# A change to a kernel

A Trainium2 kernel in raw Bass. Each change is traced through the code before it is run; then its result is given, and at the end why.

## The inputs

From the reference program:

~~~python
kernel_name = 'mk_seq_postln_d1_jaxref_r4_8f460c'
~~~

The reference program's inputs, by name, type and shape:

~~~text
L0_attn_x: float32 [1, 4096, 256]
L0_attn_Wd_q_w: float32 [256, 128]
L0_attn_Wd_q_b: float32 [128]
L0_attn_Wu_q_w: float32 [128, 256]
L0_attn_Wu_q_b: float32 [256]
L0_attn_Wq_r_w: float32 [128, 256]
L0_attn_Wq_r_b: float32 [256]
L0_attn_Wk_r_w: float32 [256, 256]
L0_attn_Wk_r_b: float32 [256]
L0_attn_Wd_kv_w: float32 [256, 128]
L0_attn_Wd_kv_b: float32 [128]
L0_attn_Wu_k_w: float32 [128, 256]
L0_attn_Wu_k_b: float32 [256]
L0_attn_Wu_v_w: float32 [128, 256]
L0_attn_Wu_v_b: float32 [256]
L0_attn_Wo_w: float32 [256, 256]
L0_attn_Wo_b: float32 [256]
L0_ffn_weight_int8: int8 [256, 256]
L0_ffn_weight_scale: float32 [256, 1]
L0_ffn_bias: float32 [256]
~~~

## The kernel

This version passes the check below. Parts that the changes do not touch are left out, as marked.

~~~python
import numpy as np
import concourse.bass as bass
from concourse import mybir
from contextlib import ExitStack
S = 4096
D = 256
DQ = 128
H = 16
HD = D // H
EPS = 1e-5
SCALE = 1.0 / float(np.sqrt(np.float32(H + DQ + DQ)))
CH = 512
NCH = S // CH
HALF = S // 2
TH = HALF // 128
NT = 2 * H
PAIRS = NT // 2
KT = S // 128
QB = HALF // CH
BATCHES1 = ((TH, 22), (22, 28), (28, KT))
BATCHES2 = ((0, 12), (12, 22), (22, KT))
UPPER = KT // 2
BY_VECTOR = (15, 30, 31)
FIRST_BY_VECTOR = (15,)
SLOTS, SLOT = 3, 2
D_BANK, OT = 6, 7
RING = 24
def by_vector(t):
    return BY_VECTOR if t else FIRST_BY_VECTOR
def head_blocks(t):
    low, high = ([kt for kt in half if kt not in by_vector(t)] for half in (range(UPPER), range(UPPER, KT)))
    both = min(len(low), len(high))
    blocks = [b for n in range(both) for j in range(QB) for b in ((low[n], j), (high[n], j))]
    return blocks + [(kt, j) for kt in low[both:] + high[both:] for j in range(QB)]
HEAD_BLOCKS = [head_blocks(t) for t in range(NT)]
GROUPS = [(t, blocks[n:n + SLOT]) for t, blocks in enumerate(HEAD_BLOCKS) for n in range(0, len(blocks), SLOT)]
STEPS_ALL = len(GROUPS)
HEAD_STEP = [next(g for g, (of, _) in enumerate(GROUPS) if of == t) for t in range(NT)] + [STEPS_ALL]
TILES = [(t, kt) for t in range(NT) for kt in by_vector(t)]
CYCLES = len(TILES)
PLACE = {(t, kt, j): (g * SLOT + k) % RING for g, (t, blocks) in enumerate(GROUPS) for k, (kt, j) in enumerate(blocks)}
PERIOD = (HEAD_STEP[2] - HEAD_STEP[1]) / len(BY_VECTOR)
SPREAD, BLOCK_PHASE, VALUE_PHASE = 0.9, 1, 0
HEAD_GAP = 6
COPY_EARLY = 3
START = 0
def block_step(n):
    c, j = divmod(n, QB)
    s = START + int(c * PERIOD + j * PERIOD * SPREAD / QB)
    while s % SLOTS != BLOCK_PHASE:
        s += 1
    return s
BLOCK_STEP = [min(block_step(n), STEPS_ALL - 1) for n in range(QB * CYCLES)]
assert BLOCK_STEP == sorted(BLOCK_STEP)
def make_values():
    at = [[] for _ in range(STEPS_ALL + 1)]
    step = 0
    for t in range(NT):
        first = HEAD_STEP[t]
        ready = [(first + n // SLOT, kt) for n, (kt, j) in enumerate(HEAD_BLOCKS[t]) if j == QB - 1]
        for kt in by_vector(t):
            last = QB * TILES.index((t, kt)) + 2 * QB - 1
            done = BLOCK_STEP[last] + 5 if last < len(BLOCK_STEP) else STEPS_ALL
            ready.append((max(done, first + HEAD_GAP + 6), kt))
        step = max(step, first + HEAD_GAP)
        for g, kt in sorted(ready):
            step = max(step, g)
            while step < STEPS_ALL and (step % SLOTS != VALUE_PHASE or len(at[step]) == 2):
                step += 1
            at[min(step, STEPS_ALL)].append((t, kt))
        step += 1
    return at
VALUES = make_values()
VALUE_ORDER = [v for at in VALUES for v in at]
assert [t for t, _ in VALUE_ORDER] == [t for t in range(NT) for _ in range(KT)]
VALUE_COUNT = {v: n + 1 for n, v in enumerate(VALUE_ORDER)}
VALUES_END = [max(s for s, at in enumerate(VALUES) if any(of == t for of, _ in at)) for t in range(NT)]
def ring_need(g):
    before = g - RING // SLOT
    return max(VALUE_COUNT[GROUPS[before][0], kt] for kt, _ in GROUPS[before][1]) if before >= 0 else 0
VALUES_FIRST = [min(s for s, at in enumerate(VALUES) if any(of == t for of, _ in at)) for t in range(NT)]
COPY_AFTER = {max(n for n, s in enumerate(BLOCK_STEP) if s <= VALUES_FIRST[t + 1] - COPY_EARLY): t for t in range(NT - 1)}
assert len(COPY_AFTER) == NT - 1
HK = 3 * HD
PROJECT_CYCLE = next(c for c in range(CYCLES) if BLOCK_STEP[QB * c + QB - 1] >= HEAD_STEP[TH + 1])
PROJECT_STEP = {BLOCK_STEP[QB * (PROJECT_CYCLE + n) + QB - 1] + 4: n for n in range(TH)}
STATS_BLOCK = QB * (PROJECT_CYCLE + TH)
NORM_BLOCK = STATS_BLOCK + TH + 12
assert len(PROJECT_STEP) == TH and NORM_BLOCK + TH + 8 < QB * CYCLES
KR = 6 * HD
KM = KR + 3
K_SCALE = 2.0 ** 6
Q_SCALE = float(np.float32(SCALE / np.log(2.0) * 2.0 ** 8))
UNIT = 2.0 ** 14
EXP_SCALE = float(np.float32(np.log(2.0) / UNIT))
SHIFT_K = -(2.0 ** 7)
LOWEST = -126.0 * UNIT
TO_BITS = 2.0 ** 23 / UNIT
LEAD = 0.013534166053898067
POLY = [float(np.float32(c / LEAD)) for c in
        (0.50996422, 0.31201605, 0.16661336, -0.0021252)]
V_SCALE = float(np.float32(LEAD / 2))
THETA = (np.float32(10000.0) ** (np.float32(-2.0) * np.arange(D // 2, dtype=np.float32))
         / np.float32(D // 2)).astype(np.float32)
TURNED = 32
assert not THETA[TURNED // 2:].any()
FRACTION = 0.55
SUM_LOW = 2.0 ** -88
SUM_HIGH = 2.0 ** 90
SHIFT_MOST = 126.0 / (1.0 - FRACTION) * FRACTION * UNIT / -SHIFT_K
SQUARE_MOST = 6.0e4 ** 2
MAGIC = 1.5 * 2.0 ** 23
W_DQ, W_DKV, W_KR, W_UK, W_QR, W_UQ, W_UV, W_O, W_END = np.cumsum(
    [0, 2 * DQ, 2 * DQ, 2 * D, D, D, D, D, 2 * D]).tolist()
B_DQ, B_DKV, B_KR, B_UK, B_QR, B_UQ, B_UV, B_END = 0, 1, 2, 4, 6, 8, 10, 12
def build(nc, xT_d, x_d, w_d, bias_d, rows_d, tab_d, sel_d, ident_d, w8_d, out_d,
# ... lines 117 to 120 left out
    int32 = mybir.dt.int32
    ALU = mybir.AluOpType
    ACT = mybir.ActivationFunctionType
    AX = mybir.AxisListType.X
    ds = bass.ds
    ctx = ExitStack()
    with ctx:
        def sb(name, shape, dt):
            return ctx.enter_context(nc.sbuf_tensor(name, shape, dt))
        def sem(name):
            return ctx.enter_context(nc.semaphore(name))
        def dram(name, shape, dt):
            return nc.dram_tensor(name, shape, dt).ap()
# ... lines 134 to 171 left out
        pool_a = sb("parts_or_sums", [128, 4 * 3 * CH], fp32)
# ... lines 173 to 175 left out
        o_raw, turned, row_inv = (pool_a[:, n * CH:(n + 1) * CH] for n in range(3))
# ... lines 177 to 194 left out
        arena = sb("arena", [128, 30 * 1024], fp32)
        def cut(at, shape, dt=fp32):
            n = int(np.prod(shape)) // (2 if dt in (bf16, fp16) else 1)
            a = arena[:, at:at + n]
            if dt != fp32:
                a = a.bitcast(dt)
            if len(shape) == 2:
                a = a.rearrange("p (a b) -> p a b", b=shape[1])
            return a
        K1 = 1024
        C = {n: [cut((2 * m + p) * K1, (2, CH)) for p in range(2)] for m, n in enumerate("kq")}
        A = {n: [cut(4 * K1 + (2 * m + p) * CH, (CH,)) for p in range(2)] for m, n in enumerate("kq")}
        B = {n: [cut(6 * K1 + (2 * m + p) * CH, (CH,))[0:TURNED, :] for p in range(2)] for m, n in enumerate("kq")}
# ... lines 208 to 210 left out
        sq = {n: cut((13 + 4 * m) * K1, (2, S), bf16) for m, n in enumerate("kq")}
        shift_row = cut(21 * K1, (HALF,), fp16)[0:1, :]
        V = arena[:, 22 * K1:30 * K1].rearrange("p (h t r) -> p h t r", h=H, r=HD)
        P = arena[:, 0:RING * CH]
        bits = arena[:, 12 * K1:14 * K1]
        mantissa = arena[:, 14 * K1:16 * K1]
        power = arena[:, 16 * K1:18 * K1]
        poly = [arena[:, (18 + 2 * p) * K1:(20 + 2 * p) * K1] for p in range(2)]
        Y = cut(22 * K1, (KT, D))
# ... lines 220 to 222 left out
        Z = [ctkv[:, :].rearrange("p (t n) -> p t n", n=D), cut(4 * K1, (TH, D))]
# ... lines 224 to 229 left out
        def heads_out(half, k, at, n, rows=slice(0, 128)):
            if half == 0:
                return ctkv[rows, k * HALF + at:k * HALF + at + n]
            return (bits, mantissa)[k][rows, at:at + n]
        PS = ctx.enter_context(nc.psum_tensor("PS", [128, 8 * CH], fp32))
        def bank(b, n=1):
            return PS[:, b * CH:(b + n) * CH]
        s_w = sem("first_weights_in")
# ... lines 238 to 254 left out
        s_m = sem("shifts_out")
# ... lines 256 to 319 left out
        fast, full = Attention("a_"), Attention("f_")
        b_qk = sem("block_scores")
        b_bits = sem("block_bits")
# ... lines 323 to 325 left out
        p_proj = sem("first_tiles_projected")
        p_added = sem("first_residuals_added")
        p_rs = sem("first_inverse_deviations")
        PV0, QK0, NORM0 = 2 * KT, 2, 14
        NSTEP = 7
        EV0, ST0, RP0 = 8, 16, 12
        GRP = 8
        STEPS = 8
        ROPE = 6
        E0 = EV0 + GRP * NCH
        VALUE_BANKS = [4, 5, 6, 7, 4, 5, 6, 7, 0, 1, 2, 3, 4, 5, 6, 7]
        def load_stack(sp, s, t, par):
            h = t % H
            for half in range(2):
                low = 64 * half
                for at, first, n in ((0, 0, 2), (2, 0, 1)):
                    sp.dma_start(Kst[par][low + HD * at:low + HD * (at + n), :],
                                 k_rows[first:first + n, ds(h, 1), :, half * HALF:(half + 1) * HALF]
                                 .rearrange("a h r c -> (a h) r c")).then_inc(s, 16)
                for at, first, n in ((0, 0, 1), (1, 0, 2)):
                    sp.dma_start(Qst[par][low + HD * at:low + HD * (at + n), :],
                                 q_rows[first:first + n, ds(t, 1), :, :]
                                 .rearrange("a h r c -> (a h) r c")).then_inc(s, 16)
        def load_shift(sp, s, t, par):
            for half in range(2):
                sp.dma_start(Qst[par][64 * half + HK:64 * half + HK + 1, :], m_rows[ds(t, 1), :]).then_inc(s, 16)
        STACK_INC = 10 * 16
        NOT_FIRST = [kt for kt in BY_VECTOR if kt not in FIRST_BY_VECTOR]
        assert NOT_FIRST == list(range(KT - len(NOT_FIRST), KT))
        ONES_ALL = 3 + len(by_vector(0)) + len(by_vector(1)) + 1
        def load_values(sp, s, t, par):
            sp.dma_start(Vh[par][:, :, 0:HD],
                         v_dram[ds(t % H, 1), :, :].rearrange("a p (t r) -> (a p) t r", r=HD)).then_inc(s, 16)
        def load_thirds(sp, s, t):
            h = t % H
            def head_rows(src, at, first, n, copies):
                part = src[first:first + n, ds(at, 1), :, :].rearrange("a h r c -> (a h) r c")
                return part if n == copies else part.broadcast_to([copies, HD, part.shape[2]])
            first = 0
            for n in (3, 2, 1):
                sp.dma_start(K3[HD * first:HD * (first + n), :], head_rows(k3_rows, h, 0, n, n)).then_inc(s, 16)
                sp.dma_start(Q3[HD * first:HD * (first + n), :], head_rows(q3_rows, t, 3 - n, 1, n)).then_inc(s, 16)
                first += n
        def store_head(sp, a, t, count, par):
            sp.wait_ge(a.norm, NORM0 + NSTEP * count + 5)
            for j in range(QB):
                sp.dma_start(o_rows[ds(t, 1), :, j * CH:(j + 1) * CH].rearrange("a r c -> (a r) c"),
                             o_norm[par][32 * j:32 * j + HD, :]).then_inc(a.out[par], 16)
        def attention_sync(sp, a, first, end):
            for t in range(first, end):
                par = t % 2
                sp.wait_ge(a.qk, QK0 + HEAD_STEP[t + 1])
                load_stack(sp, a.stack[par], t + 2, par)
                load_shift(sp, a.stack[par], t + 2, par)
                store_head(sp, a, t, t, par)
                load_values(sp, a.vh[par], t + 2, par)
        def load_heads(sp, a, half, parts):
            for par in range(2):
                sp.wait_ge(a.out[par], 1 + 16 * QB * (PAIRS // 2 if half == 0 else PAIRS - 1))
            for k, rows in parts:
                sp.dma_start(heads_out(half, k, 0, HALF, rows),
                             o_dram[half, k * 128 + rows.start:k * 128 + rows.stop, :]).then_inc(a.heads[half], 16)
        EVERY, MOST = slice(0, 128), slice(0, 128 - 2 * HD)
        def last_heads(sp, a):
            for par in range(2):
                first = 128 - (2 - par) * HD
                sp.wait_ge(a.norm, NORM0 + NSTEP * (NT - 2 + par) + 5)
                for j in range(QB):
                    sp.dma_start(heads_out(1, 1, j * CH, CH, slice(first, first + HD)),
                                 o_norm[par][32 * j:32 * j + HD, :]).then_inc(a.last, 16)
        def attention_tensor(pe, a):
            def score_block(out, par, kt, j):
                low = 64 * (kt // UPPER)
                at = kt % UPPER * 128
                return nc.tensor.matmul(out, Kst[par][low:low + HK + 1, at:at + 128],
                                        Qst[par][low:low + HK + 1, j * CH:(j + 1) * CH], start=True, stop=True)
            def scores(g):
                t, blocks = GROUPS[g]
                if g == HEAD_STEP[t]:
                    pe.wait_ge(a.stack[t % 2], STACK_INC * (t // 2 + 1))
                for k, (kt, j) in enumerate(blocks):
                    last = score_block(bank(g % SLOTS * SLOT + k), t % 2, kt, j)
                last.then_inc(a.qk, 1)
            def block(n):
                c, j = divmod(n, QB)
                t, kt = TILES[c]
                if j == 0 and kt == by_vector(t)[0]:
                    pe.wait_ge(a.stack[t % 2], STACK_INC * (t // 2 + 1))
                if j == 0 and PROJECT_CYCLE < c <= PROJECT_CYCLE + TH:
                    pe.wait_ge(p_added, c - PROJECT_CYCLE)
                if n:
                    pe.wait_ge(b_bits, n)
                score_block(bank(D_BANK), t % 2, kt, j).then_inc(b_qk, 1)
            def values(t, kt):
                first, last_kt = VALUE_ORDER[KT * t][1], VALUE_ORDER[KT * t + KT - 1][1]
                if kt == first:
                    pe.wait_ge(a.vh[t % 2], 16 * (t // 2 + 1))
                    if t:
                        pe.wait_ge(a.norm, NORM0 + NSTEP * (t - 1) + 1)
                    if t == 2:
                        pe.wait_ge(s_ones, ONES_ALL)
                vector = kt in by_vector(t)
                if vector:
                    c = TILES.index((t, kt))
                    pe.wait_ge(b_exp, c + 1)
                for j in range(QB):
                    at = None if vector else PLACE[t, kt, j]
                    moving = poly[c % 2][:, j * CH:(j + 1) * CH] if vector else P[:, at * CH:(at + 1) * CH]
                    last = nc.tensor.matmul(PS[32 * j:32 * j + 32, OT * CH:(OT + 1) * CH],
                                            Vh[t % 2][:, kt, :], moving, start=kt == first, stop=kt == last_kt)
                last.then_inc(a.pv, 1)
            def project_first(n):
                if n == 0:
                    pe.wait_ge(a.heads[0], 16 * 2)
                    pe.wait_ge(a.yb, KT)
                pe.wait_ge(b_bits, QB * (PROJECT_CYCLE + n + 1))
                project_tile(n, PS[:, D_BANK * CH:D_BANK * CH + D]).then_inc(p_proj, 1)
            bias_out()
            for g in range(SLOTS):
                scores(g)
# ... lines 446 to 457 left out
        def bias_out():
            for k in range(2):
                last = nc.tensor.matmul(PS[:, OT * CH:OT * CH + D], bv_wide[:, k, :],
                                        w[:, W_O + k * D:W_O + (k + 1) * D], start=k == 0, stop=k == 1)
            last.then_inc(s_bo, 1)
        def project_tile(t, out, cs=(0, 1), starts=True, stops=True):
            for c in cs:
                last = nc.tensor.matmul(out, heads_out(t // TH, c, t % TH * 128, 128),
                                        w[:, W_O + c * D:W_O + (c + 1) * D], start=c == 0 and starts, stop=c == 1 and stops)
            return last
        PROJECT = (5, 6, 7)
        def project_half(pe, a, half):
            pe.wait_ge(a.heads[half], 16 * 2)
            for g in range(TH // 2):
                n = TH // 2 * half + g
                if g >= len(PROJECT):
                    pe.wait_ge(a.added, n - len(PROJECT) + 1)
                for k in range(2):
                    at = PROJECT[g % len(PROJECT)] * CH + k * D
                    last = project_tile(2 * n + k, PS[:, at:at + D])
                last.then_inc(a.proj, 1)
            pe.wait_ge(a.added, TH // 2 * (half + 1))
        def serial_attention_tensor(pe, a):
            with pe.Fori(0, NT) as t:
                pe.wait_ge(a.stack[0], 7 * 16 * (t + 1))
                pe.wait_ge(a.vh[0], 16 * (t + 1))
                for kt in range(KT):
# ... lines 485 to 497 left out
        def serial_attention_scalar(act, a):
            with act.Fori(0, NT) as t:
                for kt in range(KT):
                    act.wait_ge(a.qk, QK0 + KT * t + kt + 1)
                    act.wait_ge(a.pv, PV0 + KT * t + kt)
                    nc.scalar.activation(P3, bank(0, QB), ACT.Exp, scale=EXP_SCALE,
                                         bias=small[:, 8 + (kt in BY_VECTOR):9 + (kt in BY_VECTOR)]).then_inc(a.exp, 1)
        def serial_attention_vector(dve, a):
            with dve.Fori(0, NT // 2) as i:
                for par in range(2):
                    norm(dve, a, 2 * i + par, i, par)
        def serial_attention_sync(sp, a):
            def one(t, par):
                sp.wait_ge(a.qk, QK0 + KT * t)
                load_thirds(sp, a.stack[0], t)
                sp.dma_start(Q3[KR:KM, :],
                             m3_rows[:, ds(t, 1), :].rearrange("a b c -> a (b c)")).then_inc(a.stack[0], 16)
                sp.wait_ge(a.pv, PV0 + KT * t)
                load_values(sp, a.vh[0], t, 0)
                store_head(sp, a, t, t, par)
# ... lines 518 to 526 left out
        def add_tiles(dve, a, n, b):
            y2 = Y[:, 2 * n:2 * n + 2, :]
            dve.wait_ge(a.proj, n + 1)
            nc.vector.tensor_tensor(y2, bank(b).rearrange("p (a b) -> p a b", a=2), y2, ALU.add).then_inc(a.added, 1)
        def add_half(dve, a, half):
            for g in range(TH // 2):
                add_tiles(dve, a, TH // 2 * half + g, PROJECT[g % len(PROJECT)])
        def tile_stats(s, n):
            for t in (2 * n, 2 * n + 1):
                nc.vector.bn_stats(bn[:, t, :], Y[:, t, :]).then_inc(s, 1)
        def tile_moments(s, n):
            for t in (2 * n, 2 * n + 1):
                nc.vector.bn_aggr(mv[:, t, :], bn[:, t, :]).then_inc(s, 1)
        def stats(dve, a, tiles):
            for t in tiles:
                nc.vector.bn_stats(bn[:, t, :], Y[:, t, :]).then_inc(a.bn, 1)
            dve.wait_ge(a.bn, tiles[-1] + 1)
            for t in tiles:
                nc.vector.bn_aggr(mv[:, t, :], bn[:, t, :]).then_inc(a.mv, 1)
        def deviation(s, first, end):
            nc.scalar.activation(rstd[:, first:end], mv[:, first:end, 1], ACT.Sqrt, bias=small[:, 6:7]).then_inc(s, 1)
        def inverse(dve, s, count, first, end):
            nc.vector.reciprocal(rstd[:, first:end], rstd[:, first:end]).then_inc(s, 1)
            dve.wait_ge(s, count + 1)
            nc.vector.scalar_tensor_tensor(out=nmr[:, first:end], in0=mv[:, first:end, 0], scalar=-1.0,
                                           in1=rstd[:, first:end], op0=ALU.mult, op1=ALU.mult).then_inc(s, 1)
        def norm_by_vector(s, tiles):
            for t in tiles:
                nc.vector.tensor_scalar(Y[:, t, :], Y[:, t, :], rstd[:, t:t + 1], nmr[:, t:t + 1],
                                        ALU.mult, ALU.add).then_inc(s, 1)
        def norm_by_scalar(s, tiles):
            for t in tiles:
                nc.scalar.activation(Y[:, t, :], Y[:, t, :], ACT.Identity, bias=nmr[:, t:t + 1],
                                     scale=rstd[:, t:t + 1]).then_inc(s, 1)
        def largest(s, q):
            nc.vector.tensor_reduce(absmax[:, q:q + 1], Y[:, 8 * q:8 * q + 8, :].rearrange("p t n -> p (t n)"),
                                    AX, ALU.max, apply_absolute_value=True).then_inc(s, 1)
        def add_out_bias(s):
            for t in range(KT):
                nc.gpsimd.tensor_tensor(Y[:, t, :], Y[:, t, :], bo, ALU.add).then_inc(s, 1)
        def add_ffn_bias(s, half, first=0, end=TH):
            for t in range(first, end):
                nc.gpsimd.tensor_tensor(Z[half][:, t, :], Y[:, TH * half + t, :], fb, ALU.add).then_inc(s, 1)
        VECTOR_ROUNDS = 7
        def scale_and_round(engine, part, s, done):
            q = qf[:, part * 1024:(part + 1) * 1024]
            engine.tensor_scalar(q, Y[:, 4 * part:4 * part + 4, :].rearrange("p t n -> p (t n)"), xs[:, 1:2], -128.0,
                                 ALU.mult, ALU.max).then_inc(s, 1)
            engine.wait_ge(s, done + 1)
            engine.tensor_scalar(q, q, 127.0, MAGIC, ALU.min, ALU.add).then_inc(s, 1)
        def attention_scalar(act, a):
            waited = 0
            for g, (t, blocks) in enumerate(GROUPS):
                if ring_need(g) > waited:
                    waited = ring_need(g)
                    act.wait_ge(a.pv, PV0 + waited)
                act.wait_ge(a.qk, QK0 + g + 1)
                k, at = len(blocks), g * SLOT % RING
                nc.scalar.activation(P[:, at * CH:(at + k) * CH], bank(g % SLOTS * SLOT, k),
                                     ACT.Exp, scale=EXP_SCALE).then_inc(a.exp, 1)
        def norm(dve, a, count, i, par):
            norm_copy(dve, a, count)
            norm_rest(dve, a, count, i, par)
        def norm_copy(dve, a, count):
            dve.wait_ge(a.pv, PV0 + KT * count + KT)
            nc.vector.tensor_copy(o_raw, bank(OT)).then_inc(a.norm, 1)
        def norm_rest(dve, a, count, i, par):
            base = NORM0 + NSTEP * count
            dve.wait_ge(a.norm, base + 1)
            nc.vector.transpose(turned, o_raw).then_inc(a.norm, 1)
            dve.wait_ge(a.norm, base + 2)
            sums = turned.rearrange("p (b r) -> p b r", r=32)[:, :, HD]
            nc.vector.reciprocal(sum_inv[:, :], sums).then_inc(a.norm, 1)
            dve.wait_ge(a.norm, base + 3)
            nc.vector.transpose(row_inv.rearrange("p (b r) -> p b r", r=32),
                                sum_inv[:, :].unsqueeze(2).to_broadcast([128, few, 32])).then_inc(a.norm, 1)
            dve.wait_ge(a.out[par], 1 + 16 * QB * i)
            dve.wait_ge(a.norm, base + 4)
            nc.vector.tensor_tensor(o_norm[par], o_raw, row_inv, ALU.mult).then_inc(a.norm, 1)
            nc.vector.scalar_tensor_tensor(out=sums_ok[:, :], in0=sums, scalar=sum_low,
                                           in1=sums_ok[:, :], op0=ALU.is_ge, op1=ALU.mult).then_inc(a.norm, 1)
            dve.wait_ge(a.norm, base + 6)
            nc.vector.scalar_tensor_tensor(out=sums_ok[:, :], in0=sums, scalar=SUM_HIGH,
                                           in1=sums_ok[:, :], op0=ALU.is_le, op1=ALU.mult).then_inc(a.norm, 1)
            dve.wait_ge(a.norm, base + 7)
        def block_bits(dve, n, j):
            dve.wait_ge(b_qk, n + 1)
            nc.vector.tensor_scalar(bits[:, j * CH:(j + 1) * CH].bitcast(int32), bank(D_BANK), LOWEST, TO_BITS,
                                    ALU.max, ALU.mult).then_inc(b_bits, 1)
        def split_bits(dve, n, between=None):
            dve.wait_ge(b_bits, QB * (n + 1))
            if n:
                dve.wait_ge(b_exp, n)
            nc.vector.tensor_scalar(mantissa.bitcast(int32), bits.bitcast(int32), 0x007FFFFF, 0x3F800000,
                                    ALU.bitwise_and, ALU.bitwise_or).then_inc(b_split, 1)
            if between is not None:
                between()
            nc.vector.tensor_scalar(power.bitcast(int32), bits.bitcast(int32), 0x7F800000, 0x40000000,
                                    ALU.bitwise_and, ALU.bitwise_xor).then_inc(b_split, 1)
        def poly_step(dve, a, c, j):
            t = poly[c % 2]
            if j == 0:
                dve.wait_ge(b_split, 2 * (c + 1))
                if c >= 2:
                    dve.wait_ge(a.pv, PV0 + VALUE_COUNT[TILES[c - 2]])
                nc.vector.scalar_tensor_tensor(out=t, in0=mantissa, scalar=POLY[3], in1=mantissa,
                                               op0=ALU.add, op1=ALU.mult).then_inc(b_poly, 1)
            else:
                dve.wait_ge(b_poly, 3 * c + j)
                last = nc.vector.scalar_tensor_tensor(out=t, in0=t, scalar=POLY[3 - j],
                                                      in1=power if j == 3 else mantissa,
                                                      op0=ALU.add, op1=ALU.mult)
                last.then_inc(b_exp if j == 3 else b_poly, 1)
        def attention_vector(dve, a, hooks):
            copied = None
            for c in range(CYCLES):
                for j in range(QB):
                    n = QB * c + j
                    if j == 0 and c:
                        dve.wait_ge(b_split, 2 * c)
                    block_bits(dve, n, j)
                    if copied is not None:
                        norm_rest(dve, a, copied, copied // 2, copied % 2)
                        copied = None
                    if c:
                        poly_step(dve, a, c - 1, j)
                    if n in COPY_AFTER:
                        copied = COPY_AFTER[n]
                        norm_copy(dve, a, copied)
                    if n in hooks:
                        hooks[n]()
                first = c - PROJECT_CYCLE
                split_bits(dve, c, (lambda: add_first(dve, first)) if 0 <= first < TH else None)
            if copied is not None:
                norm_rest(dve, a, copied, copied // 2, copied % 2)
            for j in range(QB):
                poly_step(dve, a, CYCLES - 1, j)
        def add_first(dve, n):
            dve.wait_ge(p_proj, n + 1)
            nc.vector.tensor_tensor(Y[:, n, :], PS[:, D_BANK * CH:D_BANK * CH + D], Y[:, n, :], ALU.add).then_inc(p_added, 1)
        block_ = ctx.enter_context(nc.Block())
        @block_.sync
        def _(sp):
            def load_x(c, par):
                sp.dma_start(xT[par], xT_d[:, ds(c * CH, CH)].rearrange("(k p) c -> p k c", k=2)).then_inc(s_x[par], 16)
            def load_tables(c, par):
                sp.dma_start(tab[par], tab_d[:, :, ds(c * CH, CH)]).then_inc(s_tab[par], 16)
# ... lines 674 to 685 left out
                def chunk_of(dst):
                    return dst.rearrange("(k p) c -> p k c", k=2)
                def q_chunk(src):
                    return src[ds(half, 1), :, ds((2 * ii + par) * CH, CH)].rearrange("a f c -> (a f) c")
# ... lines 690 to 699 left out
            def next_chunk(c, par):
                sp.wait_ge(s_mm, GRP * c + 5)
                load_x(c + 2, par)
                sp.wait_ge(s_rope, RP0 + ROPE * (c + 1))
                load_tables(c + 2, par)
# ... lines 705 to 776 left out
            def store(ready, count, first, end):
                sp.wait_ge(ready, count)
                sp.dma_start(out_d[first * 128:end * 128, :].rearrange("(t p) n -> p t n", p=128),
                             Y[:, first:end, :]).then_inc(e_out, 16)
# ... lines 781 to 788 left out
        def _(pe):
            pe.wait_ge(s_w, 48)
            def project(e, out_bank, lhsT, rhs):
                for k, (l, r) in enumerate(zip(lhsT, rhs)):
                    last = nc.tensor.matmul(bank(out_bank), l, r, start=k == 0, stop=k == len(lhsT) - 1)
                last.then_inc(s_mm, 1)
# ... lines 795 to 800 left out
                    def wcut(at, k=0, width=0, lo=0):
                        return w[:, at + k * width + lo:at + k * width + lo + 128]
                    def group(e, lhsT, rhs):
                        pe.wait_ge(s_ev, EV0 + GRP * (c - 1) + e + 1)
                        project(e, e, lhsT, rhs)
# ... lines 806 to 816 left out
            def make_values(first, end, evacuated):
                for n in range(first, end):
                    pe.wait_ge(s_ev, E0 + evacuated[n - first])
                    for k in range(2):
                        kt = 2 * n + k
                        at = VALUE_BANKS[n] * CH + k * D
                        last = nc.tensor.matmul(PS[:, at:at + D], ctkv[:, kt * 128:(kt + 1) * 128],
                                                w[:, W_UV:W_UV + D], start=True, stop=True)
                    last.then_inc(s_mm, 1)
            def lengths(n, half, first_bank):
                for c in range(NCH // 2):
                    for k in range(2):
                        at = half * HALF + c * CH
                        last = nc.tensor.matmul(PS[0:H, (first_bank + c) * CH:(first_bank + c + 1) * CH], sel[:, k, :],
                                                sq[n][:, k, at:at + CH], start=k == 0, stop=k == 1)
                last.then_inc(s_len, 1)
            DONE = ST0 + STEPS * NCH
# ... lines 834 to 856 left out
            attention_tensor(pe, fast)
            pe.wait_ge(fast.exp, STEPS_ALL)
            pe.wait_ge(fast.heads[1], 16 * 2)
            for t in range(TH, KT):
                if t == KT - 2:
                    pe.wait_ge(fast.norm, NORM0 + NSTEP * (NT - 1) + 1)
                if t % 2 == 0:
                    nc.tensor.matmul(bank(t % TH // 2), identb[0:1, :], zero_row[:, :], start=True, stop=False)
                project_tile(t, PS[:, t % TH * D:(t % TH + 1) * D], (0,), starts=False)
            pe.wait_ge(fast.last, 16 * 2 * QB)
            for t in range(TH, KT):
                last = project_tile(t, PS[:, t % TH * D:(t % TH + 1) * D], (1,), stops=t % 2 == 1)
# ... lines 869 to 871 left out
            pe.wait_ge(s_bad, 2)
            nc.tensor.matmul(PS[0:1, 0:1], small[:, 1:2], ones[:, 0:1], start=True, stop=True).then_inc(s_count, 1)
            pe.wait_ge(s_flag, 1)
            bad = pe.value_load(flag[0:1, 0:1], min_val=0, max_val=1)
            with pe.If(bad == 1):
                with pe.Fori(0, NT) as t:
# ... lines 878 to 885 left out
                    pe.wait_ge(g_red, 1 + HALF // 128 * (t + 1))
                    nc.tensor.transpose(PS[0:H, 0:128], gmax[:, :], ident[:, :]).then_inc(g_tr, 1)
                pe.wait_ge(g_m, 1 + 4 * NT)
                pe.wait_ge(fast.added, KT // 2)
                pe.wait_ge(t_rows, 1)
                serial_attention_tensor(pe, full)
                pe.wait_ge(full.yb, KT)
                pe.wait_ge(full.norm, NORM0 + NSTEP * (NT - 1) + 1)
                project_half(pe, full, 0)
                project_half(pe, full, 1)
                pe.wait_ge(full.am, 2)
            pe.wait_ge(e_am, 3)
            nc.tensor.transpose(PS[0:1, 0:128], small[:, 2:3], ident[:, :]).then_inc(e_t1, 1)
            pe.wait_ge(e_sc, 3)
            nc.tensor.matmul(PS[:, CH:CH + 2], ones[0:1, :], small[0:1, 4:6], start=True, stop=True).then_inc(e_t2, 1)
            def transposes(n):
                pe.wait_ge(e_qi, n + 1)
                if n >= 4:
                    pe.wait_ge(e_qt, n - 3)
                tb = bank(n % 4).bitcast(bf16)
                for c in range(2):
                    for t in range(4):
                        at = (c * 4 + t) * 128
                        last = nc.tensor.transpose(tb[:, at:at + 128], qi[:, 4 * n + t, c * 128:(c + 1) * 128],
                                                   identb[:, :])
                last.then_inc(e_tr, 1)
# ... lines 912 to 960 left out
            def values_out(first, end):
                for n in range(first, end):
                    act.wait_ge(s_mm, GRP * NCH + n + 1)
                    b = VALUE_BANKS[n]
                    for k in range(2):
                        kt = 2 * n + k
                        last = nc.scalar.activation(
                            V[:, :, kt, :], PS[:, b * CH + k * D:b * CH + (k + 1) * D].rearrange("p (h r) -> p h r", r=HD),
                            ACT.Copy, scale=V_SCALE if kt in BY_VECTOR else 1.0)
                    last.then_inc(s_ev, 1)
            def shifts(half, first_bank):
                act.wait_ge(s_len, 3 + half)
                act.wait_ge(s_dve, ST0 + STEPS * NCH + 4)
                nc.scalar.activation(shift[:, half * HALF:(half + 1) * HALF],
                                     PS[0:H, first_bank * CH:first_bank * CH + HALF], ACT.Sqrt,
                                     scale=kmax[:, 3:4]).then_inc(s_shift, 1)
# ... lines 977 to 1092 left out
        def _(dve):
# ... lines 1094 to 1161 left out
            dve.wait_ge(s_bo, 1)
            nc.vector.tensor_tensor(bo, PS[:, OT * CH:OT * CH + D], bo, ALU.add).then_inc(s_bo2, 1)
            def check_range():
                dve.wait_ge(s_range, 2)
                for n in range(3):
                    nc.vector.tensor_scalar(range_ok[:, n:n + 1], kmax[:, (2, 4, 5)[n]:(2, 4, 5)[n] + 1],
                                            SQUARE_MOST, None, ALU.is_le).then_inc(s_range, 1)
                dve.wait_ge(s_range, 5)
                nc.vector.tensor_tensor(kmax[:, 4:5], kmax[:, 4:5], kmax[:, 5:6], ALU.max).then_inc(s_range, 1)
                dve.wait_ge(s_range, 6)
                nc.vector.tensor_tensor(kmax[:, 4:5], kmax[:, 4:5], kmax[:, 3:4], ALU.mult).then_inc(s_range, 1)
                dve.wait_ge(s_range, 7)
                nc.vector.tensor_scalar(range_ok[:, 3:4], kmax[:, 4:5], SHIFT_MOST ** 2, None, ALU.is_le).then_inc(s_range, 1)
                dve.wait_ge(s_range, 8)
                for n in range(4):
# ... lines 1177 to 1180 left out
            def ffn_weights():
                nc.vector.tensor_tensor(wscaled, w8[:, :, :], fs2, ALU.mult).then_inc(s_wp, 1)
                for n in range(3):
                    dve.wait_ge(s_wp, 2 * n + 1)
                    nc.vector.tensor_copy(wparts[n], wscaled).then_inc(s_wp, 1)
                    if n < 2:
                        dve.wait_ge(s_wp, 2 * n + 2)
                        nc.vector.tensor_tensor(wscaled, wscaled, wparts[n], ALU.subtract).then_inc(s_wp, 1)
            def first_stats(n):
                if n < TH:
                    nc.vector.bn_stats(bn[:, n, :], Y[:, n, :]).then_inc(fast.bn, 1)
                if n:
                    dve.wait_ge(fast.bn, n)
                    nc.vector.bn_aggr(mv[:, n - 1, :], bn[:, n - 1, :]).then_inc(fast.mv, 1)
            def first_norms(n):
                if n == 0:
                    dve.wait_ge(p_rs, 4)
                norm_by_vector(fast.z, (n,))
            def first_largest(q):
                dve.wait_ge(fast.z, 8 * q + 8)
                largest(fast.am, q)
            hooks = {STATS_BLOCK + n: lambda n=n: first_stats(n) for n in range(TH + 1)}
            hooks.update({NORM_BLOCK + n: lambda n=n: first_norms(n) for n in range(TH)})
            hooks.update({NORM_BLOCK + TH + 4 * q: lambda q=q: first_largest(q) for q in range(2)})
            hooks.update({40: check_range, 50: ffn_weights})
            attention_vector(dve, fast, hooks)
            norm(dve, fast, NT - 1, (NT - 1) // 2, (NT - 1) % 2)
            nc.vector.tensor_reduce(small[:, 0:1], sums_ok[:, :], AX, ALU.min).then_inc(s_bad, 1)
            dve.wait_ge(s_bad, 1)
            nc.vector.tensor_scalar(small[:, 1:2], small[:, 0:1], -1.0, 1.0, ALU.mult, ALU.add).then_inc(s_bad, 1)
            for g in range(TH // 2 + 2):
                n = TH // 2 + g
# ... lines 1213 to 1224 left out
            dve.wait_ge(s_count, 1)
            nc.vector.tensor_scalar(flag[:, :], PS[0:1, 0:1], 1.0, None, ALU.min).then_inc(s_flag, 1)
            dve.wait_ge(fast.sd, 3)
            inverse(dve, fast.rs, 4, *BATCHES1[2])
# ... lines 1229 to 1232 left out
            with dve.If(bad == 1):
# ... lines 1234 to 1247 left out
                with dve.Fori(0, NT) as t:
                    for qt in range(HALF // 128):
                        dve.wait_ge(g_s, HALF // 128 * t + qt + 1)
                        nc.vector.reduce_max(gmax[:, qt:qt + 1], PS[:, :], AX).then_inc(g_red, 1)
                    dve.wait_ge(g_tr, t + 1)
                    dve.wait_ge(g_out, 1 + 16 * t)
# ... lines 1254 to 1320 left out
_A = "L0_attn_"
_F = "L0_ffn_"
def kernel(**inputs):
    import concourse.bacc as bacc
    from concourse.bass_utils import run_bass_kernel_spmd
    def get(name):
        return np.asarray(inputs[name])
    def fold(m):
        return m.reshape(-1, 128, m.shape[1]).transpose(1, 0, 2).reshape(128, -1)
    def columns(b):
        return b.reshape(-1, 128).T
    x = get(_A + "x").reshape(S, D)
    angle = (np.arange(S, dtype=np.float32)[None, :] * np.repeat(THETA[:TURNED // 2], 2)[:, None]).astype(np.float32)
    sign = np.tile(np.float32([-1, 1]), TURNED // 2)[:, None]
# ... lines 1335 to 1354 left out
    for name, a in arrays.items():
        given[name + "_dram"] = a = np.ascontiguousarray(a)
        args.append(nc.dram_tensor(name + "_dram", a.shape, mybir.dt.from_np(a.dtype), kind="ExternalInput").ap())
    args.append(nc.dram_tensor("out", (S, D), mybir.dt.float32, kind="ExternalOutput").ap())
# ... lines 1359 to 1362 left out
~~~

## The check

Each version is built for the chip and then run in the instruction-level simulator with its race detector on. The run must end, and the outputs must be finite and agree with the reference within bounds. A version can fail by a data race, a semaphore race, a deadlock, NaN or inf, wrong values, a read of memory that it has not written, or a refusal by the build. The simulator fills memory that was never written with NaN and refuses most reads of bytes that still belong to an earlier tile.

## Change 1, to the kernel above

~~~diff
--- before.py
+++ after.py
@@ -23,8 +23,8 @@
 BY_VECTOR = (15, 30, 31)
 FIRST_BY_VECTOR = (15,)
 SLOTS, SLOT = 3, 2
-D_BANK, OT = 6, 7
-RING = 24
+BANKS = (6, 7)
+RING = 30
 def by_vector(t):
     return BY_VECTOR if t else FIRST_BY_VECTOR
 def head_blocks(t):
@@ -39,53 +39,75 @@
 TILES = [(t, kt) for t in range(NT) for kt in by_vector(t)]
 CYCLES = len(TILES)
 PLACE = {(t, kt, j): (g * SLOT + k) % RING for g, (t, blocks) in enumerate(GROUPS) for k, (kt, j) in enumerate(blocks)}
-PERIOD = (HEAD_STEP[2] - HEAD_STEP[1]) / len(BY_VECTOR)
-SPREAD, BLOCK_PHASE, VALUE_PHASE = 0.9, 1, 0
-HEAD_GAP = 6
-COPY_EARLY = 3
-START = 0
-def block_step(n):
-    c, j = divmod(n, QB)
-    s = START + int(c * PERIOD + j * PERIOD * SPREAD / QB)
-    while s % SLOTS != BLOCK_PHASE:
-        s += 1
-    return s
-BLOCK_STEP = [min(block_step(n), STEPS_ALL - 1) for n in range(QB * CYCLES)]
-assert BLOCK_STEP == sorted(BLOCK_STEP)
+LAG = 6
+VALUE_PHASE = 0
+FIRST_BLOCKS = 14
+BEFORE = 4
+BEHIND = 5
+VECTOR_LATE = 4
+URGENT = 6
+def value_steps(t):
+    length = HEAD_STEP[t + 1] - HEAD_STEP[t]
+    steps = []
+    for k in range(KT):
+        s = HEAD_STEP[t] + LAG + k * length // KT
+        s += (VALUE_PHASE - s) % SLOTS
+        steps.append(min(s, STEPS_ALL))
+    return steps
+VALUE_STEPS = [value_steps(t) for t in range(NT)]
+TURN = [steps[0] for steps in VALUE_STEPS] + [STEPS_ALL]
+def make_block_steps():
+    steps = []
+    for t in range(NT):
+        first = TURN[t] + BEHIND if t else 0
+        last = TURN[t + 1] - BEFORE if t + 1 < NT else STEPS_ALL - 20
+        n = FIRST_BLOCKS if t == 0 else len(BY_VECTOR) * QB
+        n = min(n, QB * CYCLES - len(steps))
+        for k in range(n):
+            s = first + (last - first) * k // (n - 1)
+            s += s % SLOTS == VALUE_PHASE and k < n - 1
+            steps.append(s)
+    return steps
+BLOCK_STEP = make_block_steps()
+assert BLOCK_STEP == sorted(BLOCK_STEP) and len(BLOCK_STEP) == QB * CYCLES
+COPY_AFTER = {FIRST_BLOCKS - 1 + len(BY_VECTOR) * QB * t: t for t in range(NT - 1)}
+COPY_BLOCK = {t: n for n, t in COPY_AFTER.items()}
+def value_bank(t):
+    return BANKS[(t + 1) % 2]
+def block_bank(n):
+    return BANKS[sum(n > of for of in COPY_AFTER) % 2]
 def make_values():
     at = [[] for _ in range(STEPS_ALL + 1)]
-    step = 0
     for t in range(NT):
-        first = HEAD_STEP[t]
-        ready = [(first + n // SLOT, kt) for n, (kt, j) in enumerate(HEAD_BLOCKS[t]) if j == QB - 1]
+        places = {kt: [HEAD_STEP[t] + n // SLOT for n, (of, j) in enumerate(HEAD_BLOCKS[t]) if of == kt] for kt in range(KT)}
+        scalar = sorted((at_steps[-1], at_steps[0], kt) for kt, at_steps in places.items() if at_steps)
+        vector = []
         for kt in by_vector(t):
             last = QB * TILES.index((t, kt)) + 2 * QB - 1
-            done = BLOCK_STEP[last] + 5 if last < len(BLOCK_STEP) else STEPS_ALL
-            ready.append((max(done, first + HEAD_GAP + 6), kt))
-        step = max(step, first + HEAD_GAP)
-        for g, kt in sorted(ready):
-            step = max(step, g)
-            while step < STEPS_ALL and (step % SLOTS != VALUE_PHASE or len(at[step]) == 2):
-                step += 1
-            at[min(step, STEPS_ALL)].append((t, kt))
-        step += 1
+            vector.append((BLOCK_STEP[last] + VECTOR_LATE if last < len(BLOCK_STEP) else STEPS_ALL, kt))
+        for s in VALUE_STEPS[t]:
+            urgent = scalar and scalar[0][1] + RING // SLOT - 1 < s + URGENT
+            if vector and not urgent and (vector[0][0] <= s or not scalar):
+                at[max(s, min(vector[0][0], STEPS_ALL))].append((t, vector.pop(0)[1]))
+            else:
+                s = max(s, min(scalar[0][0], STEPS_ALL))
+                at[s].append((t, scalar.pop(0)[2]))
     return at
 VALUES = make_values()
 VALUE_ORDER = [v for at in VALUES for v in at]
 assert [t for t, _ in VALUE_ORDER] == [t for t in range(NT) for _ in range(KT)]
 VALUE_COUNT = {v: n + 1 for n, v in enumerate(VALUE_ORDER)}
-VALUES_END = [max(s for s, at in enumerate(VALUES) if any(of == t for of, _ in at)) for t in range(NT)]
 def ring_need(g):
     before = g - RING // SLOT
     return max(VALUE_COUNT[GROUPS[before][0], kt] for kt, _ in GROUPS[before][1]) if before >= 0 else 0
-VALUES_FIRST = [min(s for s, at in enumerate(VALUES) if any(of == t for of, _ in at)) for t in range(NT)]
-COPY_AFTER = {max(n for n, s in enumerate(BLOCK_STEP) if s <= VALUES_FIRST[t + 1] - COPY_EARLY): t for t in range(NT - 1)}
-assert len(COPY_AFTER) == NT - 1
 HK = 3 * HD
 PROJECT_CYCLE = next(c for c in range(CYCLES) if BLOCK_STEP[QB * c + QB - 1] >= HEAD_STEP[TH + 1])
-PROJECT_STEP = {BLOCK_STEP[QB * (PROJECT_CYCLE + n) + QB - 1] + 4: n for n in range(TH)}
+PROJECT_STEP = {min(BLOCK_STEP[QB * (PROJECT_CYCLE + n) + QB - 1] + 3, BLOCK_STEP[QB * (PROJECT_CYCLE + n + 1)] - 1): n for n in range(TH)}
 STATS_BLOCK = QB * (PROJECT_CYCLE + TH)
 NORM_BLOCK = STATS_BLOCK + TH + 12
+def project_bank(n):
+    return block_bank(QB * (PROJECT_CYCLE + n) + QB - 1)
+OT = value_bank(0)
 assert len(PROJECT_STEP) == TH and NORM_BLOCK + TH + 8 < QB * CYCLES
 KR = 6 * HD
 KM = KR + 3
@@ -211,7 +233,12 @@
         sq = {n: cut((13 + 4 * m) * K1, (2, S), bf16) for m, n in enumerate("kq")}
         shift_row = cut(21 * K1, (HALF,), fp16)[0:1, :]
         V = arena[:, 22 * K1:30 * K1].rearrange("p (h t r) -> p h t r", h=H, r=HD)
-        P = arena[:, 0:RING * CH]
+        RING_A, RING_B = 24, 5
+        def ring(at, n=1):
+            if at < RING_A:
+                return arena[:, at * CH:(at + n) * CH]
+            return pool_a[:, (RING_B + at - RING_A) * CH:(RING_B + at - RING_A + n) * CH]
+        assert RING_A % SLOT == 0 and RING_B + RING - RING_A <= 12
         bits = arena[:, 12 * K1:14 * K1]
         mantissa = arena[:, 14 * K1:16 * K1]
         power = arena[:, 16 * K1:18 * K1]
@@ -413,15 +440,17 @@
                     pe.wait_ge(a.stack[t % 2], STACK_INC * (t // 2 + 1))
                 if j == 0 and PROJECT_CYCLE < c <= PROJECT_CYCLE + TH:
                     pe.wait_ge(p_added, c - PROJECT_CYCLE)
+                if n - 1 in COPY_AFTER:
+                    pe.wait_ge(a.norm, NORM0 + NSTEP * COPY_AFTER[n - 1] + 1)
                 if n:
                     pe.wait_ge(b_bits, n)
-                score_block(bank(D_BANK), t % 2, kt, j).then_inc(b_qk, 1)
+                score_block(bank(block_bank(n)), t % 2, kt, j).then_inc(b_qk, 1)
             def values(t, kt):
                 first, last_kt = VALUE_ORDER[KT * t][1], VALUE_ORDER[KT * t + KT - 1][1]
                 if kt == first:
                     pe.wait_ge(a.vh[t % 2], 16 * (t // 2 + 1))
                     if t:
-                        pe.wait_ge(a.norm, NORM0 + NSTEP * (t - 1) + 1)
+                        pe.wait_ge(b_bits, COPY_BLOCK[t - 1] + 1)
                     if t == 2:
                         pe.wait_ge(s_ones, ONES_ALL)
                 vector = kt in by_vector(t)
@@ -430,8 +459,8 @@
                     pe.wait_ge(b_exp, c + 1)
                 for j in range(QB):
                     at = None if vector else PLACE[t, kt, j]
-                    moving = poly[c % 2][:, j * CH:(j + 1) * CH] if vector else P[:, at * CH:(at + 1) * CH]
-                    last = nc.tensor.matmul(PS[32 * j:32 * j + 32, OT * CH:(OT + 1) * CH],
+                    moving = poly[c % 2][:, j * CH:(j + 1) * CH] if vector else ring(at)
+                    last = nc.tensor.matmul(bank(value_bank(t))[32 * j:32 * j + 32, :],
                                             Vh[t % 2][:, kt, :], moving, start=kt == first, stop=kt == last_kt)
                 last.then_inc(a.pv, 1)
             def project_first(n):
@@ -439,7 +468,7 @@
                     pe.wait_ge(a.heads[0], 16 * 2)
                     pe.wait_ge(a.yb, KT)
                 pe.wait_ge(b_bits, QB * (PROJECT_CYCLE + n + 1))
-                project_tile(n, PS[:, D_BANK * CH:D_BANK * CH + D]).then_inc(p_proj, 1)
+                project_tile(n, bank(project_bank(n))[:, 0:D]).then_inc(p_proj, 1)
             bias_out()
             for g in range(SLOTS):
                 scores(g)
@@ -582,14 +611,17 @@
                     act.wait_ge(a.pv, PV0 + waited)
                 act.wait_ge(a.qk, QK0 + g + 1)
                 k, at = len(blocks), g * SLOT % RING
-                nc.scalar.activation(P[:, at * CH:(at + k) * CH], bank(g % SLOTS * SLOT, k),
+                if at == RING_A and g < RING:
+                    act.wait_ge(s_m, 16 * 2)
+                    act.wait_ge(a.stack[1], STACK_INC)
+                nc.scalar.activation(ring(at, k), bank(g % SLOTS * SLOT, k),
                                      ACT.Exp, scale=EXP_SCALE).then_inc(a.exp, 1)
         def norm(dve, a, count, i, par):
-            norm_copy(dve, a, count)
+            norm_copy(dve, a, count, OT)
             norm_rest(dve, a, count, i, par)
-        def norm_copy(dve, a, count):
+        def norm_copy(dve, a, count, b):
             dve.wait_ge(a.pv, PV0 + KT * count + KT)
-            nc.vector.tensor_copy(o_raw, bank(OT)).then_inc(a.norm, 1)
+            nc.vector.tensor_copy(o_raw, bank(b)).then_inc(a.norm, 1)
         def norm_rest(dve, a, count, i, par):
             base = NORM0 + NSTEP * count
             dve.wait_ge(a.norm, base + 1)
@@ -611,16 +643,14 @@
             dve.wait_ge(a.norm, base + 7)
         def block_bits(dve, n, j):
             dve.wait_ge(b_qk, n + 1)
-            nc.vector.tensor_scalar(bits[:, j * CH:(j + 1) * CH].bitcast(int32), bank(D_BANK), LOWEST, TO_BITS,
+            nc.vector.tensor_scalar(bits[:, j * CH:(j + 1) * CH].bitcast(int32), bank(block_bank(n)), LOWEST, TO_BITS,
                                     ALU.max, ALU.mult).then_inc(b_bits, 1)
-        def split_bits(dve, n, between=None):
+        def split_bits(dve, n):
             dve.wait_ge(b_bits, QB * (n + 1))
             if n:
                 dve.wait_ge(b_exp, n)
             nc.vector.tensor_scalar(mantissa.bitcast(int32), bits.bitcast(int32), 0x007FFFFF, 0x3F800000,
                                     ALU.bitwise_and, ALU.bitwise_or).then_inc(b_split, 1)
-            if between is not None:
-                between()
             nc.vector.tensor_scalar(power.bitcast(int32), bits.bitcast(int32), 0x7F800000, 0x40000000,
                                     ALU.bitwise_and, ALU.bitwise_xor).then_inc(b_split, 1)
         def poly_step(dve, a, c, j):
@@ -638,32 +668,30 @@
                                                       op0=ALU.add, op1=ALU.mult)
                 last.then_inc(b_exp if j == 3 else b_poly, 1)
         def attention_vector(dve, a, hooks):
-            copied = None
             for c in range(CYCLES):
                 for j in range(QB):
                     n = QB * c + j
                     if j == 0 and c:
                         dve.wait_ge(b_split, 2 * c)
                     block_bits(dve, n, j)
-                    if copied is not None:
-                        norm_rest(dve, a, copied, copied // 2, copied % 2)
-                        copied = None
                     if c:
                         poly_step(dve, a, c - 1, j)
                     if n in COPY_AFTER:
-                        copied = COPY_AFTER[n]
-                        norm_copy(dve, a, copied)
+                        t = COPY_AFTER[n]
+                        norm_copy(dve, a, t, value_bank(t))
+                        norm_rest(dve, a, t, t // 2, t % 2)
                     if n in hooks:
                         hooks[n]()
-                first = c - PROJECT_CYCLE
-                split_bits(dve, c, (lambda: add_first(dve, first)) if 0 <= first < TH else None)
-            if copied is not None:
-                norm_rest(dve, a, copied, copied // 2, copied % 2)
+                if 0 <= c - PROJECT_CYCLE < TH:
+                    add_first(dve, c - PROJECT_CYCLE)
+                split_bits(dve, c)
             for j in range(QB):
                 poly_step(dve, a, CYCLES - 1, j)
+            norm_copy(dve, a, NT - 1, value_bank(NT - 1))
+            norm_rest(dve, a, NT - 1, (NT - 1) // 2, (NT - 1) % 2)
         def add_first(dve, n):
             dve.wait_ge(p_proj, n + 1)
-            nc.vector.tensor_tensor(Y[:, n, :], PS[:, D_BANK * CH:D_BANK * CH + D], Y[:, n, :], ALU.add).then_inc(p_added, 1)
+            nc.vector.tensor_tensor(Y[:, n, :], bank(project_bank(n))[:, 0:D], Y[:, n, :], ALU.add).then_inc(p_added, 1)
         block_ = ctx.enter_context(nc.Block())
         @block_.sync
         def _(sp):
@@ -1204,7 +1232,6 @@
             hooks.update({NORM_BLOCK + TH + 4 * q: lambda q=q: first_largest(q) for q in range(2)})
             hooks.update({40: check_range, 50: ffn_weights})
             attention_vector(dve, fast, hooks)
-            norm(dve, fast, NT - 1, (NT - 1) // 2, (NT - 1) % 2)
             nc.vector.tensor_reduce(small[:, 0:1], sums_ok[:, :], AX, ALU.min).then_inc(s_bad, 1)
             dve.wait_ge(s_bad, 1)
             nc.vector.tensor_scalar(small[:, 1:2], small[:, 0:1], -1.0, 1.0, ALU.mult, ALU.add).then_inc(s_bad, 1)
~~~

### Trace

1. The diff, hunk by hunk.
 - Constants: `BANKS = (6, 7)` replaces `D_BANK, OT`; `RING` goes from 24 to 30.
 - Scheduling: new `VALUE_STEPS`, `TURN`, `BLOCK_STEP`, `COPY_AFTER`, `value_bank`, `block_bank`, `make_values`, `PROJECT_STEP`, `project_bank`; `OT = value_bank(0)`.
 - `ring()`: slots 24..29 move into `pool_a`, blocks 5..10.
 - PE `block`: a new wait on `a.norm` and an alternating bank. PE `values`: waits on `b_bits` instead of `a.norm`, and the bank alternates. `project_first`: bank by `project_bank`.
 - ACT: new waits on `s_m` and `a.stack[1]` at slot 24.
 - DVE: `norm_copy` takes a bank; `norm_rest` follows at once; `add_first` moves ahead of `split_bits`; the last head's norm moves into `attention_vector`.

2. Numbers. QB is 4, CYCLES is 1 + 31·3 = 94, so there are 376 blocks. Head 0 has 31·4 = 124 ring blocks, 62 groups; later heads have 116, 58 groups. HEAD_STEP[1] = 62, HEAD_STEP[2] = 120, HEAD_STEP[31] = 1802, STEPS_ALL = 1860. `make_block_steps` gives 14 blocks to head 0, 12 each to heads 1..30 (374 in all), and 2 to head 31. The length assertion holds and `n - 1` is never 0.

3. First trips. TURN[0] = 6 and TURN[1] = 69, so blocks 0..13 lie at 5k over 0..65, moved by one off multiples of 3: 1, 5, 10, ... Does head 0's first value, into bank 7, overrun the bias sum that DVE reads there? Block 1, at step 5, waits `b_bits` 1, which DVE raises after its `bo` add; the value is at step 6. Closed.

4. Bank swap. COPY_AFTER is {13: 0, 25: 1, ..., 373: 30}. Blocks 0..13 use bank 6 and head 0's values bank 7; blocks 14..25 use bank 7 and head 1's values bank 6. Block 14 waits `NORM0 + NSTEP * COPY_AFTER[n - 1] + 1`, the copy of head 0. Head 1's values wait `b_bits` 14, the last read of bank 6 by block 13. Each side waits on the exact read it must follow.

5. Can DVE, in `norm_copy` at block 13 + 12t, stall a PE that waits on DVE? The copy needs all 32 values of head t. Head t's last vector tile is cycle 3t, whose polynomial ends at block 12t + 7, inside the window, so its `b_exp` comes earlier. Taking HEAD_STEP residue 1 mod 3, value offsets run 8, 8, 11, 11, 14, 17, ... to 62, below the next turn at 65; block 14 + 12t is at TURN + 5. No cycle appears there.

6. Ring deadlines. Pair n of a head fills groups 4n..4n+3, and its slots are reused from group 4n + 15, so its values should be issued by offset 4n + 14. In the same residue: the first vector tile at 8, pair 0 at 8 and 11 (limit 14), pair 3 at 20 (26), the second vector tile at 23, pair 4 at 26 (30), pair 8 by 41 (46), the third vector tile at 44, pair 9 by 47 (50), pair 13 by 62 (66). All meet the limit. The step loop itself, in `attention_tensor`, is partly left out, so the order within one step is not visible.

7. New ring home. Slot 28 with two blocks is `pool_a` blocks 9 and 10, inside 12; `o_raw`, `turned`, `row_inv` hold 0..2. Before the first use (g = 12) ACT waits `s_m` 32 and `a.stack[1]` 160. Whether that covers every store out of the old parts depends on `store_parts`, which is left out. All groups have 2 blocks, so no group straddles slot 24.

8. Stack reuse. Head t's last block is 12t + 3, near HEAD_STEP[t] + 17; the reload waits `QK0 + HEAD_STEP[t + 1]`. PE matmuls complete in program order by the Trainium skill's TensorE page, so those reads are over by then.

9. Projection. `project_bank(n)` is the bank of block 4c + 3. The copy blocks are 1 mod 4, so the next cycle's block 0 is in the same bank and waits `p_added`; block 13 + 12t of the switch comes after such a wait. `add_first` waits `p_proj`, issued before the next block's step. Norm counts stay 7 per head, and `base + 7` closes reuse of `o_raw`.

10. Poly buffers. `poly_step` for cycle c waits for the value of tile c − 2; with c − 2 = 3t − 1 that value is near offset 23, and PE first depends on the result at block 12t + 10, near offset 48. Fine.

11. Last head. `value_bank(31)` = BANKS[32 % 2] = bank 6; blocks 374 and 375 use bank 7. Head 31's last values are at step 1860, after the last group. DVE copies bank 6 by `norm_copy(dve, a, NT - 1, value_bank(NT - 1))`, after the last four polynomial steps and a wait for `a.pv`.

12. What does PE do next? The unchanged tail waits `fast.exp` STEPS_ALL and `fast.heads[1]` 32, then runs `for t in range(TH, KT)` with `nc.tensor.matmul(bank(t % TH // 2), identb[0:1, :], zero_row[:, :], start=True, stop=False)`. The guard is `if t == KT - 2: pe.wait_ge(fast.norm, NORM0 + NSTEP * (NT - 1) + 1)`, at t = 30, whose bank is 14 // 2 = 7. Bank 6 is taken at t = 28 (12 // 2 = 6), two trips before the guard.

13. Does another wait order t = 28 after the copy? `fast.exp` counts ACT groups only. `fast.heads[1]` follows `load_heads`, which waits `a.out[par]` up to 1 + 64·15, that is, heads 28 and 29; its MOST slice leaves out the last two heads, which come through `last_heads`, waited for only after this loop (`fast.last`). None involves head 31's copy. The left-out end of the step loop could hold a wait, but the guard at t = 30 would then have no purpose. Before the change all values sat in bank 7, which that guard covered.

14. So PE zeroes and writes bank 6 straight after the matmuls that fill it, while DVE has yet to read head 31's sums, with no semaphore between. The Trainium skill's PSUM page says a TensorE write and a VectorE read in the same bank and quadrant at once is an error, and its rule is to semaphore-guard PSUM by bank × quadrant.

15. Weighing. Steady-state swapping, ring deadlines and projection close; the `pool_a` sharing rests partly on unseen lines. The tail's bank 6 is unordered on every schedule, and the detector should report it as a PE write against the DVE read. Stale or zeroed sums would also give wrong values, but the race is expected first.

Verdict before the run: it fails with a data race (chance of passing: 6 in 100).

### Result

The version failed with a data race.

~~~text
PsumBankConflict: PSUM bank conflict (core 0): PE WRITE(PS) and the earlier DVE READ(PS) both use PSUM bank 6, partitions 0-31, and nothing orders them: the earlier instruction is DVE instruction #1326 and engine PE is only synchronized with DVE instructions through #1325.
Prior Instruction I-21243 : DVE TensorCopy wait:S[a_value_products]>=1088 out=[dt.float32@parts_or_sums_set:[[6144, 128], [1, 512]]] in=[dt.float32@PS_set+3072:[[4096, 128], [1, 512]]]  update:S[a_normalised_step]++1
Current Instruction I-12414 :  PE Matmult out=[dt.float32@PS_set+3072:[[4096, 128], [1, 512]]] in=[dt.bfloat16@zero_row_set:[[512, 1], [1, 512]], dt.bfloat16@identb_set:[[128, 1], [1, 128]]] start_tensor_calc=True stop_tensor_calc=False tile_size=(32, 128) tile_position=(0, 0) 
~~~

## Trying a fix

Steps 11 to 13 found this: `out` at `PS_set+3072` is 6 · 512, bank 6, which `value_bank(31)` picks; DVE #1326 is the copy waiting for 1088 = 64 + 32 · 32. PE reaches it at t = 28, ahead of the guard at t = 30. The wait must come with that bank's trip.

~~~diff
--- before.py
+++ after.py
@@ -887,5 +887,5 @@
             pe.wait_ge(fast.heads[1], 16 * 2)
             for t in range(TH, KT):
-                if t == KT - 2:
+                if t % TH == 2 * value_bank(NT - 1):
                     pe.wait_ge(fast.norm, NORM0 + NSTEP * (NT - 1) + 1)
                 if t % 2 == 0:
~~~

The wait now runs at t = 28, before the zeroing matmul on bank 6, and its count is raised by head 31's copy. Bank 7 at t = 30 was last read for block 375, which precedes `b_exp` 94 that the last vector tile's values await. The copy needs only values already issued, so no deadlock arises. What remains is a fault hidden in the tail or in left-out users of `pool_a`; that seems less likely than a pass. Chance of passing: 87 in 100.

The patched version passed the check.

The pass confirms that a wait at t = 28, where `t % TH` is 12, puts head 31's copy before each tail write of bank 6; the patched version was not run on a chip. This cures the fault and adds no needless order: trips 28 and 29 both write that bank, and 30 and 31 were already behind the guard. Given up is the overlap of trips 28 and 29 with the wait for the copy.

## Why change 1 failed

The deciding rule, in the check's message and the Trainium skill's PSUM page, is that accesses of two engines to one bank and quadrant must be ordered, which takes a semaphore wait, direct or through other waits. Before the change every head's values sat in bank 7, so the guard at t = 30 protected the last copy. A chip is exposed as well: a collision raises an error and can give wrong data, and an early PE write destroys the sums (not run).

The trace in hindsight. The verdict before the run was right, for the real cause: steps 11 to 13 hold, and so does the conclusion of step 14. Step 14 is false in "straight after": the waits on `fast.exp` and `fast.heads[1]` and trips 16 to 27, on banks 0 to 5, come between, but none of them orders PE after head 31's copy.

Step 6 is false in "the third vector tile at 44" and "pair 8 by 41". For head 3 that tile's polynomial ends at block 43, at step 212, so it counts as ready at 216. `VALUE_STEPS` has 216 at k = 18, and the urgency test 210 + 14 < 222 fails, so the tile goes at offset 38 and pair 8 at 41 and 44. The limit 46 still holds.

Step 7 rested on `store_parts` and steps 6 and 13 partly on the step loop, all left out. The patched version keeps the `pool_a` ring and the bank swap, so the simulator settles the doubts of steps 6 and 7 for that version only. The doubt of step 13 was settled by the message of the failed run: PE was synchronized with DVE only through #1325.

To carry over. When a change makes a PSUM buffer alternate between banks, compute the bank of the last trip and check that the unchanged code after the loop waits for the last read of that bank before its first write there.
